# A change to a kernel

A Trainium2 kernel in raw Bass. Each change is traced through the code before it is run; then its result is given, and at the end why.

## The inputs

The reference program's inputs, by name, type and shape:

~~~text
L0_attn_x: float32 [16, 256, 128]
L0_attn_Wq: float32 [128, 128]
L0_attn_bq: float32 [128]
L0_attn_Wk: float32 [128, 32]
L0_attn_bk: float32 [32]
L0_attn_Wv: float32 [128, 32]
L0_attn_bv: float32 [32]
L0_attn_Wo: float32 [128, 128]
L0_attn_bo: float32 [128]
L0_attn_g1: float32 [128]
L0_attn_b1: float32 [128]
L0_attn_Wf1: float32 [128, 512]
L0_attn_bf1: float32 [512]
L0_attn_Wf2: float32 [512, 128]
L0_attn_bf2: float32 [128]
L0_attn_g2: float32 [128]
L0_attn_b2: float32 [128]
L0_ffn_gate_w: float32 [8, 128]
L0_ffn_w1: float32 [8, 448, 128]
L0_ffn_w2: float32 [8, 128, 448]
L0_ffn_w3: float32 [8, 448, 128]
~~~

## The kernel

This version passes the check below. Parts that the changes do not touch are left out, as marked.

~~~python
from contextlib import ExitStack
import numpy as np
import concourse.bass as bass
from concourse import mybir
P = 128
B, T, D = 16, 256, 128
NTOK = B * T
NT = NTOK // P
TPB = T // P
NH, NKV, HD = 16, 4, 8
G = NH // NKV
WIN = 32
NBLK = T // WIN
HALF = NBLK // 2
GW = G * WIN
assert HALF * GW == 512
DFF = 512
FC = DFF // P
E, FE = 8, 448
EC = 4
ESTRIDE = EC * P
FULL = 3 * P
REST = FE - FULL
WIDE = 7 * P
assert FULL + 2 * REST + FULL == WIDE
TILES = 6
MSTEPS = 12
SLOT_TILES = TILES * MSTEPS
assert SLOT_TILES >= (2 * NTOK + E * (P - 1)) // P
EPS = 1e-5
JITTER2 = 0.02
GROUPS_A = NT // 4
PAIRS = 2 * NT
CHUNKS = PAIRS // 8
QKV = (NH + 2 * NKV) * HD
VW = NKV * HD + NKV
NO_PAIR = 1e6
NEG = -1e30
UP_AT = {(MSTEPS, 0): (0, (0, 1)), (MSTEPS, 1): (0, (2, 3)), (MSTEPS, 2): (1, (0, 1)), (MSTEPS, 4): (1, (2, 3)),
         (MSTEPS + 1, 0): (2, (0, 1)), (MSTEPS + 1, 3): (2, (2, 3)),
         (MSTEPS + 2, 0): (3, (0, 1)), (MSTEPS + 2, 1): (3, (2, 3)), (MSTEPS + 2, 2): (4, (0, 1)), (MSTEPS + 2, 4): (4, (2, 3)),
         (MSTEPS + 3, 0): (5, (0, 1)), (MSTEPS + 3, 3): (5, (2, 3)),
         (MSTEPS + 4, 4): (6, (0, 1)), (MSTEPS + 4, 5): (6, (2, 3)),
         (MSTEPS + 6, 4): (7, (0, 1)), (MSTEPS + 6, 5): (7, (2, 3))}
DOWN_AT = {(MSTEPS, 3): 0, (MSTEPS, 5): 1, (MSTEPS + 1, 5): 2, (MSTEPS + 2, 3): 3, (MSTEPS + 2, 5): 4, (MSTEPS + 3, 5): 5,
           (MSTEPS + 5, 0): 6, (MSTEPS + 6, 6): 7}
FINISH_AT = {(MSTEPS, 5): 0, (MSTEPS + 1, 2): 1, (MSTEPS + 1, 5): 2, (MSTEPS + 2, 4): 3, (MSTEPS + 3, 1): 4, (MSTEPS + 3, 5): 5,
             (MSTEPS + 5, 4): 6, (MSTEPS + 6, 6): 7}
EXPERTS_AT = {(MSTEPS + 3, 4): 0, (MSTEPS + 4, 1): 1, (MSTEPS + 4, 3): 2, (MSTEPS + 4, 5): 3, (MSTEPS + 5, 1): 4, (MSTEPS + 5, 3): 5,
              (MSTEPS + 6, 4): 6, (MSTEPS + 6, 5): 7}
RESID_AT = {MSTEPS - 1: (), MSTEPS: (0, 1), MSTEPS + 1: (2, 3), MSTEPS + 2: (4,), MSTEPS + 3: (5,), MSTEPS + 4: (6,), MSTEPS + 5: (7,)}
def layer(nc, x, wqkv, bqkv, wo, bo, g1, b1, g2, b2, wf1, bf1, wf2, bf2, gate, w13, w2,
          ident, cosf, sinf, older, newer, qmask, vmask, tri, rev, tilegrid, iota, order, xn, ys, out):
    F32, F32R, BF16, I32 = mybir.dt.float32, mybir.dt.float32r, mybir.dt.bfloat16, mybir.dt.int32
    ALU, ACT, AX = mybir.AluOpType, mybir.ActivationFunctionType, mybir.AxisListType
    ds = bass.ds
    ctx = ExitStack()
    with ctx:
        def sb(name, shape, dt=F32):
            return ctx.enter_context(nc.sbuf_tensor(name, shape, dt))[:]
        def sem(name):
            return ctx.enter_context(nc.semaphore(name))
        x_sb = sb("x_sb", [P, NT, D])
        xn_sb = sb("xn_sb", [P, NT, D])
        h2T_sb = sb("h2T_sb", [P, NTOK])
        w13_sb = sb("w13_sb", [P, 3, WIDE])
        w2_sb = sb("w2_sb", [P, E * ESTRIDE])
        wqkv_sb = sb("wqkv_sb", [P, QKV])
        wg_sb = sb("wg_sb", [P, QKV + E])
        bqkv_sb = sb("bqkv_sb", [P, QKV])
        wo_sb = sb("wo_sb", [P, D])
        bo_sb = sb("bo_sb", [P, D])
        bf2_sb = sb("bf2_sb", [P, D])
        wf1_sb = sb("wf1_sb", [P, DFF])
        wf2_sb = sb("wf2_sb", [P, FC, D])
        cols_sb = sb("cols_sb", [P, 4 + FC])
        ident_sb = sb("ident_sb", [P, P])
        identb_sb = sb("identb_sb", [P, P], BF16)
        neg_sb = sb("neg_sb", [P, GW], BF16)
        older_sb = sb("older_sb", [P, WIN], I32)
        newer_sb = sb("newer_sb", [P, WIN])
        cos_sb = sb("cos_sb", [P, TPB * 160])
        sin_sb = sb("sin_sb", [P, TPB * 160])
        qmask_sb = sb("qmask_sb", [P, NKV])
        vmask_sb = sb("vmask_sb", [P, VW])
        tri_sb = sb("tri_sb", [P, P])
        ones_sb = sb("ones_sb", [P, P])
        rev_sb = sb("rev_sb", [P, E])
        grid_sb = sb("grid_sb", [P, SLOT_TILES * 7])
        iota_sb = sb("iota_sb", [P, P])
        order_sb = sb("order_sb", [P, PAIRS])
        hotlo = sb("hotlo", [P, 2, 8, P])
        hothi = sb("hothi", [P, 2, 8, SLOT_TILES])
        nhalf_sb = sb("nhalf_sb", [P, NT])
        eps_sb = sb("eps_sb", [P, NT])
        spare_sb = sb("spare_sb", [P, 10])
        stA = sb("stA", [P, 4, 6])
        mvA = sb("mvA", [P, NT, 2])
        veA = sb("veA", [P, 4])
        rsA = sb("rsA", [P, NT])
        vxn = sb("vxn", [P, NT])
        rs1 = sb("rs1", [P, NT])
        xnT = sb("xnT", [P, 2, 512])
        used = [0]
        def table(*shape):
            n = int(np.prod(shape))
            used[0] += n
            names = "abcd"[:len(shape)]
            flat = h2T_sb[:, used[0] - n:used[0]]
            return flat.rearrange(f"p ({' '.join(names)}) -> p {' '.join(names)}", **dict(zip(names, shape)))
        oh = table(2, NT, E)
        top = table(2, NT)
        tmp = table(2, NT, E)
        dist = table(2, NT, E)
        keep = table(2, NT, E)
        pick = table(NT)
        asum = table(NT, E)
        tot = table(NT, E)
        incl = table(NT, E)
        slotm = table(NT, E)
        cnt = sb("cnt", [P, 3, E])
        mult = sb("mult", [P, NT, 2])
        slotf = sb("slotf", [P, 2, NT])
        slothi = sb("slothi", [P, PAIRS])
        slotlo = sb("slotlo", [P, PAIRS])
        found = sb("found", [P, 2, SLOT_TILES])
        pair = sb("pair", [P, SLOT_TILES], I32)
        token = sb("token", [P, SLOT_TILES], I32)
        tef = sb("tef", [P, SLOT_TILES])
        te = sb("te", [P, SLOT_TILES], I32)
        te_row = sb("te_row", [P, SLOT_TILES], I32)
        qkb = sb("qkb", [P, TPB, 160])
        vb = sb("vb", [P, TPB, G, 32])
        ra = sb("ra", [P, TPB, 160])
        rb = sb("rb", [P, TPB, 160])
        qr = sb("qr", [P, TPB, P])
        kr = sb("kr", [P, TPB, G, 32])
        kT = sb("kT", [P, 2, G, WIN + T])
        qbd = sb("qbd", [P, 2, NBLK, NKV, WIN])
        vt = sb("vt", [P, T])
# ... lines 141 to 143 left out
        S = sb("S", [P, 2, 512])
# ... lines 145 to 165 left out
        bank = [ctx.enter_context(nc.psum_tensor(f"bank{i}", [P, 512], F32))[:] for i in range(8)]
# ... lines 167 to 204 left out
        N_SMALL = 19
        spare_column = {s: i for i, s in enumerate(("aggr_a", "stats_a", "older_psum", "x1_ready", "stats_2",
                                                    "bo_added"))}
        def spare_of(name):
            return spare_sb[:, spare_column[name]:spare_column[name] + 1]
        def wait_apart_dve(name, semaphore, value):
            nc.vector.wait_ge(semaphore, value)
            nc.vector.memset(spare_of(name), 0.0)
        def wait_apart_pool(name, semaphore, value):
            nc.gpsimd.wait_ge(semaphore, value)
            return nc.gpsimd.tensor_tensor(spare_of(name), eps_sb[:, 0:1], eps_sb[:, 0:1], ALU.add)
        def bc(ap, shape):
            return ap.broadcast_to(shape)
        def exists(b):
            return not isinstance(b, int) or 0 <= b < B
        def is_last(k):
            return isinstance(k, int) and k == B - 1
        def after_last(k):
            return isinstance(k, int) and k == B
        def within(j):
            return not isinstance(j, int) or j < SLOT_TILES
        def some(n):
            return not isinstance(n, int) or n > 0
# ... lines 228 to 247 left out
            def load_weights(n, p):
                row = sp.value_load(te_row[0:1, ds(3 * n + p, 1)], min_val=0, max_val=(E - 1) * P)
                if some(n):
                    sp.wait_ge(h3_psum, 3 * n + p - 2)
                sp.dma_start(w13_sb[:, p, :], w13[ds(row, P), :]).then_inc(weights_in[p], 16)
# ... lines 253 to 263 left out
            def load_pairs(i):
                sp.dma_start(yrow[:, i % 4], yv[:, 4 * i:4 * i + 4, :]).then_inc(pairs_in[i % 4], 16)
# ... lines 266 to 275 left out
        def _(pool):
# ... lines 277 to 282 left out
            def rstd_of_x(g):
                pool.wait_ge(aggr_a, g + 1)
                if some(g):
                    pool.wait_ge(rstd_a, g)
                nc.gpsimd.tensor_tensor(veA, mvA[:, 4 * g:4 * g + 4, 1], eps_sb[:, 0:4], ALU.add).then_inc(var_a, 1)
                pool.wait_ge(var_a, g + 1)
                nc.gpsimd.tensor_tensor(rsA[:, 4 * g:4 * g + 4], veA, nhalf_sb[:, 0:4], ALU.pow).then_inc(rstd_a, 1)
            def rstd_of_xn():
                pool.wait_ge(rstd_a, GROUPS_A)
                nc.gpsimd.tensor_tensor(vxn, mvA[:, :, 1], rsA, ALU.mult).then_inc(var_xn, 1)
                pool.wait_ge(var_xn, 1)
                nc.gpsimd.tensor_tensor(vxn, vxn, rsA, ALU.mult).then_inc(var_xn, 1)
                pool.wait_ge(var_xn, 2)
                nc.gpsimd.tensor_tensor(vxn, vxn, eps_sb, ALU.add).then_inc(var_xn, 1)
                pool.wait_ge(var_xn, 3)
                nc.gpsimd.tensor_tensor(rs1, vxn, nhalf_sb, ALU.pow).then_inc(rstd_1, 1)
# ... lines 299 to 302 left out
            def rstd2_of(b):
                pool.wait_ge(aggr_2, 2 * b + 2)
                nc.gpsimd.tensor_tensor(ve2, mv2[:, :, 1], eps_sb[:, 0:TPB], ALU.add).then_inc(var_2, 1)
                pool.wait_ge(var_2, b + 1)
                nc.gpsimd.tensor_tensor(rstd2, ve2, nhalf_sb[:, 0:TPB], ALU.pow).then_inc(rstd_2, 1)
            def gather_x(j):
                if j == 0:
                    pool.wait_ge(tokens_ready, 1)
                    pool.wait_ge(xn_stored, 16 * GROUPS_A)
                if j >= 3:
                    pool.wait_ge(xsT_psum, j - 2)
                nc.gpsimd.indirect_dma_start(
                    xsb[:, j % 3, :], None, xn, bass.IndirectOffsetOnAxis(ap=token[:, j:j + 1], axis=0)).then_inc(slots_in[j % 3], 16)
            def scatter_y(j):
                if j == 0:
                    pool.wait_ge(pairs_known, 1)
                pool.wait_ge(y_ready, j + 1)
                nc.gpsimd.indirect_dma_start(
                    ys, bass.IndirectOffsetOnAxis(ap=pair[:, j:j + 1], axis=0), ysb[:, j % 3, :], None,
                    bounds_check=2 * NTOK - 1, oob_is_err=False).then_inc(y_stored[j % 3], 16)
            def add_bo(b):
                rows = ds(b * TPB, TPB)
                if some(b):
                    wait_apart_pool("bo_added", bo_added, b)
                nc.gpsimd.tensor_tensor(xn_sb[:, rows, :], xn_sb[:, rows, :],
                                        bc(bo_sb.rearrange("p (a d) -> p a d", a=1), [P, TPB, D]), ALU.add).then_inc(bo_added, 1)
            def step(k, m=None):
                for i in range(TILES):
                    if m is not None and within(TILES * m + i + 3):
                        gather_x(TILES * m + i + 3)
                    if m is not None and some(TILES * m + i):
                        scatter_y(TILES * m + i - 1)
                    if i == 0 and exists(k - 3):
                        rstd2_of(k - 3)
                    if i == 3 and exists(k - 1):
                        add_bo(k - 1)
            for j in range(3):
                gather_x(j)
            for m in range(MSTEPS):
                step(m, m)
            scatter_y(SLOT_TILES - 1)
            def resid(i):
                group = slice(4 * i, 4 * i + 4)
                nc.gpsimd.tensor_tensor(x_sb[:, group, :], x_sb[:, group, :],
                                        bc(bf2_sb.rearrange("p (a d) -> p a d", a=1), [P, 4, D]), ALU.add).then_inc(resid_part, 1)
                pool.wait_ge(x1_ready, 2 * i + 2)
                pool.wait_ge(resid_part, i + 1)
                nc.gpsimd.tensor_tensor(x_sb[:, group, :], x_sb[:, group, :], xn_sb[:, group, 0:D], ALU.add).then_inc(resid_ready, 1)
            for k in range(MSTEPS, B + 3):
                step(k)
                for i in RESID_AT.get(k, ()):
                    resid(i)
        @block.vector
        def _(dve):
# ... lines 357 to 361 left out
            def stats_of_x(g):
                wait_apart_dve("aggr_a", aggr_a, g)
                for j in range(4):
                    last = nc.vector.bn_stats(stA[:, j, :], x_sb[:, 4 * g + j, :])
                last.then_inc(stats_a, 1)
                wait_apart_dve("stats_a", stats_a, g + 1)
                for j in range(4):
                    last = nc.vector.bn_aggr(mvA[:, 4 * g + j, :], stA[:, j, :])
                last.then_inc(aggr_a, 1)
            def normalise(g):
                dve.wait_ge(rstd_a, g + 1)
                for t in range(4 * g, 4 * g + 4):
                    last = nc.vector.tensor_scalar(xn_sb[:, t, 0:D], x_sb[:, t, :], mvA[:, t, 0:1], rsA[:, t:t + 1],
                                                   ALU.subtract, ALU.mult)
                last.then_inc(xn_ready, 1)
# ... lines 377 to 383 left out
            def values_T(b):
                dve.wait_ge(heads_psum, b + 1)
                if some(b):
                    dve.wait_ge(vbd_ready, b)
                nc.vector.transpose(vt, vp_bank[:, 0:T]).then_inc(vt_ready, 1)
            steps = [0]
            def link(*together):
                for ins in together:
                    steps[0] += 1
                    ins.then_inc(route_chain, 1)
                dve.wait_ge(route_chain, steps[0])
# ... lines 395 to 397 left out
            def per_tok(ap):
                return bc(ap.rearrange("p (t a) -> p t a", a=1), full)
            def per_exp(ap):
                return bc(ap.rearrange("p (a e) -> p a e", a=1), full)
# ... lines 402 to 435 left out
            def place(c):
                q, cols = c % 2, slice(8 * c, 8 * c + 8)
                if c >= 2:
                    dve.wait_ge(hot_used, c - 1)
                nc.vector.tensor_tensor(hotlo[:, q], bc(iota_sb.rearrange("p (a s) -> p a s", a=1), [P, 8, P]),
                                        bc(slotlo[:, cols].rearrange("p (j a) -> p j a", a=1), [P, 8, P]), ALU.is_equal)
                shape = [P, 8, SLOT_TILES]
                link(nc.vector.tensor_tensor(hothi[:, q], bc(iota_sb[:, 0:SLOT_TILES].rearrange("p (a s) -> p a s", a=1), shape),
                                             bc(slothi[:, cols].rearrange("p (j a) -> p j a", a=1), shape), ALU.is_equal))
                nc.vector.tensor_tensor(hothi[:, q], hothi[:, q], bc(order_sb[:, cols].rearrange("p (j a) -> p j a", a=1), shape),
                                        ALU.mult).then_inc(hot_ready, 1)
# ... lines 447 to 470 left out
            def pair_distances():
                link(nc.vector.scalar_tensor_tensor(tmp[:, 0], sc, -1.0, sc, ALU.mult, ALU.max))
                for c in range(2):
                    link(nc.vector.tensor_tensor(dist[:, c], per_tok(top[:, c, :]), sc, ALU.subtract))
                    link(nc.vector.tensor_tensor(tmp[:, 1], tmp[:, 0], per_tok(top[:, c, :]), ALU.max))
                    link(nc.vector.scalar_tensor_tensor(keep[:, c], tmp[:, 1], JITTER2, dist[:, c], ALU.mult, ALU.is_ge))
                link(nc.vector.tensor_tensor(tmp[:, 0], keep[:, 1], oh[:, 0], ALU.mult))
                link(nc.vector.tensor_tensor(keep[:, 1], keep[:, 1], tmp[:, 0], ALU.subtract))
                nc.vector.tensor_scalar(dist, dist, 0.0, None, ALU.max).then_inc(dist_ready, 1)
            def pair_weights():
                dve.wait_ge(route_exp, 1)
                link(nc.vector.tensor_tensor(tmp, dist, keep, ALU.mult))
                for c in range(2):
                    link(nc.vector.tensor_reduce(mult[:, :, c], tmp[:, c], AX.X, ALU.add))
                nc.vector.reciprocal(mult, mult).then_inc(mult_ready, 1)
            def add_bias(b):
                dve.wait_ge(qkv_scaled, b + 1)
                if some(b):
                    dve.wait_ge(heads_psum, b)
                rows = ds(b * TPB, TPB)
                nc.vector.tensor_tensor(qkb, qkv_sb[:, rows, 0:160],
                                        bc(bqkv_sb[:, 0:160].rearrange("p (a c) -> p a c", a=1), [P, TPB, 160]), ALU.add)
                nc.vector.tensor_tensor(vb, bc(qkv_sb[:, rows, 160:QKV].rearrange("p t (a c) -> p t a c", a=1), [P, TPB, G, 32]),
                                        bc(bqkv_sb[:, 160:QKV].rearrange("p (a b c) -> p a b c", a=1, b=1), [P, TPB, G, 32]),
                                        ALU.add).then_inc(qkv_biased, 1)
# ... lines 496 to 515 left out
            def values(b, p):
                dve.wait_ge(vt_ready, b + 1)
                if some(b - 1):
                    dve.wait_ge(pv_psum, b - 1)
                nc.vector.tensor_tensor(
                    vbd[:, p, 1:NBLK + 1, 0:NKV * HD], vt.rearrange("p (n c) -> p n c", n=NBLK),
                    bc(vmask_sb[:, 0:NKV * HD].rearrange("p (a c) -> p a c", a=1), [P, NBLK, NKV * HD]),
                    ALU.mult).then_inc(vbd_ready, 1)
            def value_steps(b, p):
                dve.wait_ge(vbd_ready, b + 1)
                if some(b - 1):
                    dve.wait_ge(pv_psum, b - 1)
                nc.vector.tensor_tensor(dv[:, p, :, 0:NKV * HD], vbd[:, p, 1:NBLK + 1, 0:NKV * HD],
                                        vbd[:, p, 0:NBLK, 0:NKV * HD], ALU.subtract).then_inc(dv_ready, 1)
            def shift(b, h):
                row = "p (a k) -> p a k"
                half = S[:, h].rearrange(row, k=WIN)
                dve.wait_ge(own_kept, 2 * b + h + 1)
                wait_apart_dve("older_psum", older_psum, 2 * b + h + 1)
                nc.vector.copy_predicated(half, bc(older_sb.rearrange("p (a k) -> p a k", a=1), [P, HALF * G, WIN]),
                                          bank[1].rearrange(row, k=WIN)).then_inc(chosen, 1)
                dve.wait_ge(chosen, 2 * b + h + 1)
                nc.vector.tensor_reduce(rmax[:, h], half, AX.X, ALU.max).then_inc(rowmax_ready, 1)
                dve.wait_ge(rowmax_ready, 2 * b + h + 1)
                nc.vector.tensor_tensor(half, half, bc(rmax[:, h].rearrange("p (a k) -> p a k", k=1), [P, HALF * G, WIN]),
                                        ALU.subtract).then_inc(shifted, 1)
            def weights_T(b, h):
                dve.wait_ge(exp_ready, b + 1)
                if some(b):
                    dve.wait_ge(pv_psum, b)
                    dve.wait_ge(pO_ready, b)
                nc.vector.transpose(pT[:, HALF * h:HALF * h + HALF].rearrange("p n g q -> p (n g q)"), S[:, h]).then_inc(pT_ready, 1)
            def newer_part(b):
                dve.wait_ge(pT_ready, 2 * b + 2)
                if some(b):
                    dve.wait_ge(pv_psum, b)
                nc.vector.tensor_tensor(pO.rearrange("p n g q -> p (n g) q"), pT.rearrange("p n g q -> p (n g) q"),
                                        bc(newer_sb.rearrange("p (a q) -> p a q", a=1), [P, NBLK * G, WIN]),
                                        ALU.mult).then_inc(pO_ready, 1)
            def norm(b):
                dve.wait_ge(pv_psum, b + 1)
                pv = turn_bank[:, 0:NBLK * VW].rearrange("p (n c) -> p n c", c=VW)
                nc.vector.reciprocal(rsum, pv[:, :, NKV * HD:VW]).then_inc(rsum_ready, 1)
                dve.wait_ge(rsum_ready, b + 1)
                nc.vector.tensor_tensor(
                    on.rearrange("p (n h d) -> p n h d", h=NKV, d=HD),
                    pv[:, :, 0:NKV * HD].rearrange("p n (h d) -> p n h d", d=HD),
                    bc(rsum.rearrange("p n (h a) -> p n h a", a=1), [P, NBLK, NKV, HD]), ALU.mult).then_inc(pv_normed, 1)
                dve.wait_ge(pv_normed, b + 1)
                nc.vector.transpose(outT, on).then_inc(outT_ready, 1)
            def residual(b):
                dve.wait_ge(wo_psum, b + 1)
                dve.wait_ge(bo_added, b + 1)
                rows = ds(b * TPB, TPB)
                nc.vector.tensor_tensor(xn_sb[:, rows, :], vp_bank[:, T:2 * T].rearrange("p (t d) -> p t d", t=TPB),
                                        xn_sb[:, rows, :], ALU.add).then_inc(x1_ready, 1)
                wait_apart_dve("x1_ready", x1_ready, b + 1)
                for t in range(TPB):
                    last = nc.vector.bn_stats(st2[:, t, :], xn_sb[:, ds(b * TPB + t, 1), 0:D].rearrange("p a d -> p (a d)"))
                last.then_inc(stats_2, 1)
                if some(b):
                    dve.wait_ge(h2_ready, b)
                wait_apart_dve("stats_2", stats_2, b + 1)
                for t in range(TPB):
                    nc.vector.bn_aggr(mv2[:, t, :], st2[:, t, :]).then_inc(aggr_2, 1)
            def h2_of(b):
                dve.wait_ge(rstd_2, b + 1)
                if some(b):
                    dve.wait_ge(h2T_psum, b)
                for t in range(TPB):
                    last = nc.vector.tensor_scalar(
                        h2[:, t, :], xn_sb[:, ds(b * TPB + t, 1), 0:D].rearrange("p a d -> p (a d)"),
                        mv2[:, t, 0:1], rstd2[:, t:t + 1], ALU.subtract, ALU.mult)
                last.then_inc(h2_ready, 1)
            def take_xsT(m, i, p):
                j = TILES * m + i
                dve.wait_ge(xsT_psum, j + 1)
                if some(j - 1):
                    dve.wait_ge(h3_psum, j - 1)
                nc.vector.tensor_copy(xsT[:, p, :], y_bank[:, D:D + P]).then_inc(xsT_ready, 1)
            def gated(m, i, p):
                j = TILES * m + i
                dve.wait_ge(h3_psum, j + 1)
                dve.wait_ge(silu_ready, j + 1)
                if some(j - 1):
                    dve.wait_ge(y_psum, j - 1)
                nc.vector.tensor_tensor(inter[REST:P, p, FULL:ESTRIDE], h1_bank[REST:P, FULL:ESTRIDE],
                                        act1[REST:P, p, FULL:ESTRIDE], ALU.mult)
                nc.vector.tensor_tensor(inter[:, p, 0:FULL], h3_bank[:, 0:FULL], act1[:, p, 0:FULL], ALU.mult).then_inc(inter_ready, 1)
            def add_experts(i):
                dve.wait_ge(resid_ready, i + 1)
                if i < 6:
                    dve.wait_ge(ff_added, i + 1)
                dve.wait_ge(pairs_in[i % 4], 16 * (i // 4 + 1))
                for c in range(2):
                    for t in range(4 * i, 4 * i + 4):
                        last = nc.vector.scalar_tensor_tensor(
                            x_sb[:, t, :], yrow[:, i % 4, t % 4, c * D:(c + 1) * D], mult[:, t, c:c + 1],
                            x_sb[:, t, :], ALU.mult, ALU.add)
                    last.then_inc((first_added, second_added)[c], 1)
                    dve.wait_ge((first_added, second_added)[c], i + 1)
            def finish(i):
                group = slice(4 * i, 4 * i + 4)
                dve.wait_ge(down_psum, i + 1)
                dve.wait_ge(resid_ready, i + 1)
                nc.vector.tensor_tensor(x_sb[:, group, :], bank[6 + i % 2].rearrange("p (t d) -> p t d", t=4),
                                        x_sb[:, group, :], ALU.add).then_inc(ff_added, 1)
            def step(k, p, m=None):
                def tile(i):
                    if m is not None and within(TILES * m + i + 1):
                        take_xsT(m, i + 1, (i + 1) % 2)
                    if m is not None:
                        gated(m, i, i % 2)
                def tail(i):
                    if (k, i) in FINISH_AT:
                        finish(FINISH_AT[k, i])
                    if (k, i) in EXPERTS_AT:
                        add_experts(EXPERTS_AT[k, i])
                def at(i):
                    if isinstance(k, int):
                        tail(i)
                tile(0)
                if exists(k - 1):
                    weights_T(k - 1, 0)
                    weights_T(k - 1, 1)
                    newer_part(k - 1)
                at(0)
                tile(1)
                if exists(k):
                    values(k, p)
                    value_steps(k, p)
                if exists(k + 1):
                    values_T(k + 1)
                if exists(k - 3):
                    h2_of(k - 3)
                at(1)
                tile(2)
                if exists(k):
                    shift(k, 0)
                at(2)
                tile(3)
                if exists(k):
                    shift(k, 1)
                at(3)
                tile(4)
                if exists(k + 2):
                    add_bias(k + 2)
                    rotate(k + 2)
                at(4)
                tile(5)
                if exists(k - 2):
                    residual(k - 2)
                if exists(k - 1):
                    norm(k - 1)
                at(5)
                at(6)
            dve.wait_ge(consts_set, 2)
            dve.wait_ge(mask_in, 32)
            take_xsT(0, 0, 0)
            step(0, 0, 0)
            pair_distances()
            step(1, 1, 1)
            pair_weights()
            step(2, 0, 2)
            with dve.Fori(0, (MSTEPS - 4) // 2) as i:
                step(2 * i + 3, 1, 2 * i + 3)
                step(2 * i + 4, 0, 2 * i + 4)
            step(MSTEPS - 1, 1, MSTEPS - 1)
            dve.wait_ge(mult_ready, 1)
            for k in range(MSTEPS, B + 3):
                step(k, k % 2)
        @block.scalar
        def _(act):
            act.dma_start(ident_sb, ident).then_inc(gate_in, 16)
            act.dma_start(wqkv_sb, wqkv).then_inc(gate_in, 16)
            act.dma_start(cols_sb[:, 0:1], g1).then_inc(gate_in, 16)
            act.dma_start(wg_sb[:, QKV:QKV + E], gate).then_inc(gate_in, 16)
            act.dma_start(older_sb, older).then_inc(mask_in, 16)
            act.dma_start(newer_sb, newer).then_inc(mask_in, 16)
            act.wait_ge(gate_in, 64)
            nc.scalar.activation(wg_sb[:, 0:QKV], wqkv_sb, ACT.Copy, scale=g1c).then_inc(wqkv_scaled, 1)
            def take_xnT(g):
                act.wait_ge(xnT_psum, g + 1)
                if some(g - 1):
                    act.wait_ge(qkv_psum, g - 1)
                nc.scalar.activation(xnT[:, g % 2, :], bank[g % 2], ACT.Copy).then_inc(xnT_ready, 1)
            def keep_qkv(g):
                act.wait_ge(qkv_psum, g + 1)
                for h in range(2):
                    last = nc.scalar.activation(
                        qkv_sb[:, 4 * g + 2 * h:4 * g + 2 * h + 2, :],
                        bank[2 + 2 * (g % 2) + h][:, 0:2 * (QKV + E)].rearrange("p (t c) -> p t c", t=2), ACT.Copy)
                last.then_inc(qkv_kept, 1)
            for g in range(GROUPS_A + 1):
                if g < GROUPS_A:
                    take_xnT(g)
                if g > 0:
                    keep_qkv(g - 1)
            act.wait_ge(qkv_kept, GROUPS_A)
            act.wait_ge(rstd_1, 1)
            for b in range(B):
                for t in range(TPB * b, TPB * b + TPB):
                    last = nc.scalar.activation(qkv_sb[:, t, 0:QKV], qkv_sb[:, t, 0:QKV], ACT.Copy, scale=rs1[:, t:t + 1])
                last.then_inc(qkv_scaled, 1)
            act.wait_ge(small_in, 16 * N_SMALL)
            def take_h2T(b):
                act.wait_ge(h2T_psum, b + 1)
                nc.scalar.activation(h2T_sb[:, ds(b * T, T)], turn_bank[:, 0:T], ACT.Identity, bias=b2c, scale=g2c
                                     ).then_inc(h2T_ready, 1)
            def take_keys(b, p):
                act.wait_ge(heads_psum, b + 1)
                if some(b - 1):
                    act.wait_ge(older_psum, 2 * (b - 1))
                for g in range(G):
                    rows = slice(g * 32, (g + 1) * 32)
                    last = nc.scalar.activation(kT[rows, p, g, WIN:WIN + T], turn_bank[rows, T:2 * T], ACT.Copy)
                last.then_inc(kT_ready, 1)
            def take_queries(b, p):
                for h in range(NKV):
                    last = nc.scalar.activation(qbd[:, p, :, h, :], turn_bank[:, 0:T].rearrange("p (n q) -> p n q", q=WIN),
                                                ACT.Copy, scale=qmask_sb[:, h:h + 1])
                last.then_inc(qbd_ready, 1)
            def keep_own(b, h):
                act.wait_ge(own_psum, 2 * b + h + 1)
                if some(b):
                    act.wait_ge(pT_ready, 2 * b)
                nc.scalar.activation(S[:, h], bank[0], ACT.Copy).then_inc(own_kept, 1)
            def exps(b):
                act.wait_ge(shifted, 2 * b + 2)
                nc.scalar.activation(S, S, ACT.Exp).then_inc(exp_ready, 1)
            def exp_of_distances():
                act.wait_ge(dist_ready, 1)
                nc.scalar.activation(dist, dist, ACT.Exp, scale=-1.0).then_inc(route_exp, 1)
            def silu(m, i, p):
                j = TILES * m + i
                act.wait_ge(h1_psum, j + 1)
                if some(j - 1):
                    act.wait_ge(inter_ready, j - 1)
                nc.scalar.activation(act1[REST:P, p, FULL:ESTRIDE], h1_bank[0:REST, FULL:ESTRIDE], ACT.Silu)
                nc.scalar.activation(act1[:, p, 0:FULL], h1_bank[:, 0:FULL], ACT.Silu).then_inc(silu_ready, 1)
            def take_y(m, i):
                act.wait_ge(y_psum, TILES * m + i + 1)
                if some(TILES // 3 * m + i // 3):
                    act.wait_ge(y_stored[i % 3], 16 * (TILES // 3 * m + i // 3))
                nc.scalar.activation(ysb[:, i % 3, :], y_bank[:, 0:D], ACT.Copy).then_inc(y_ready, 1)
            def gelu(i, chunks):
                if i == 3:
                    act.wait_ge(qkv_biased, B)
                for c in chunks:
                    act.wait_ge(up_psum, FC * i + c + 1)
                    if i >= 4:
                        act.wait_ge(down_psum, i - 3)
                    nc.scalar.activation(gT[i % 4][:, c, :], bank[4 + c % 2], ACT.Gelu, bias=cols_sb[:, 4 + c:5 + c]
                                         ).then_inc(gelu_ready, 1)
            def step(k, p, m=None):
                def gates(i):
                    if m is not None:
                        silu(m, i, i % 2)
                def products(i):
                    if m is not None and some(TILES * m + i + 1):
                        take_y(m, i)
                def tail(i):
                    if isinstance(k, int) and (k, i) in UP_AT:
                        gelu(*UP_AT[k, i])
                gates(0)
                products(-1)
                if exists(k):
                    keep_own(k, 0)
                tail(0)
                gates(1)
                products(0)
                if exists(k + 1):
                    take_keys(k + 1, 1 - p)
                tail(1)
                gates(2)
                products(1)
                if exists(k + 1):
                    take_queries(k + 1, 1 - p)
                if exists(k):
                    keep_own(k, 1)
                tail(2)
                gates(3)
                products(2)
                if exists(k - 3):
                    take_h2T(k - 3)
                tail(3)
                gates(4)
                products(3)
                tail(4)
                gates(5)
                if exists(k):
                    exps(k)
                products(4)
                tail(5)
            take_keys(0, 0)
            take_queries(0, 0)
            step(0, 0, 0)
            exp_of_distances()
            step(1, 1, 1)
            step(2, 0, 2)
            with act.Fori(0, (MSTEPS - 4) // 2) as i:
                step(2 * i + 3, 1, 2 * i + 3)
                step(2 * i + 4, 0, 2 * i + 4)
            step(MSTEPS - 1, 1, MSTEPS - 1)
            take_y(MSTEPS, -1)
            for k in range(MSTEPS, B + 3):
                step(k, k % 2)
        @block.tensor
        def _(pe):
            def transpose_xn(g):
                pe.wait_ge(xn_ready, g + 1)
                if some(g - 1):
                    pe.wait_ge(xnT_ready, g - 1)
                for j in range(4):
                    last = nc.tensor.transpose(bank[g % 2][:, j * P:(j + 1) * P], xn_sb[:, 4 * g + j, 0:D], ident_sb)
                last.then_inc(xnT_psum, 1)
            def qkv_and_gates(g):
                pe.wait_ge(xnT_ready, g + 1)
                if some(g - 1):
                    pe.wait_ge(qkv_kept, g - 1)
                for j in range(4):
                    last = nc.tensor.matmul(bank[2 + 2 * (g % 2) + j // 2][:, j % 2 * (QKV + E):(j % 2 + 1) * (QKV + E)],
                                            xnT[:, g % 2, j * P:(j + 1) * P], wg_sb, start=True, stop=True)
                last.then_inc(qkv_psum, 1)
            pe.wait_ge(gate_in, 64)
            transpose_xn(0)
            pe.wait_ge(wqkv_scaled, 1)
            for g in range(1, GROUPS_A + 1):
                if g < GROUPS_A:
                    transpose_xn(g)
                qkv_and_gates(g - 1)
            pe.wait_ge(small_in, 16 * N_SMALL)
            nc.tensor.matmul(bank[7][:, 0:QKV], bc(b1c, [P, P]), wqkv_sb, start=True, stop=True).then_inc(bias_psum, 1)
            pe.wait_ge(consts_set, 1)
            pe.wait_ge(pairs_ready, 1)
            flat = asum.rearrange("p t e -> p (t e)")
            nc.tensor.matmul(bank[6][:, 0:256], tri_sb, flat, start=True, stop=True)
            nc.tensor.matmul(bank[6][:, 256:512], ones_sb, flat, start=True, stop=True).then_inc(ranks_psum, 1)
            for c in range(CHUNKS):
                pe.wait_ge(hot_ready, c + 1)
                for i in range(8):
                    last = nc.tensor.matmul(bank[5][:, 0:SLOT_TILES], hotlo[:, c % 2, i, :], hothi[:, c % 2, i, :],
                                            start=(c == 0 and i == 0), stop=(c == CHUNKS - 1 and i == 7))
                last.then_inc(hot_used, 1)
            def heads(b):
                pe.wait_ge(rope_ready, b + 1)
                if some(b - 2):
                    pe.wait_ge(pv_normed, b - 2)
                if some(b - 3):
                    pe.wait_ge(x1_ready, b - 3)
                for t in range(TPB):
                    cols = slice(t * P, (t + 1) * P)
                    nc.tensor.transpose(turn_bank[:, cols], qr[:, t, :], ident_sb)
                    nc.tensor.transpose(turn_bank[:, T + t * P:T + (t + 1) * P], kr[:, t].rearrange("p g c -> p (g c)"), ident_sb)
                    last = nc.tensor.transpose(vp_bank[:, cols], vb[:, t].rearrange("p g c -> p (g c)"), ident_sb)
                last.then_inc(heads_psum, 1)
            def own_scores(b, p, h):
                if h == 0:
                    pe.wait_ge(qbd_ready, b + 1)
                    pe.wait_ge(kT_ready, b + 1)
                if some(2 * b + h):
                    pe.wait_ge(own_kept, 2 * b + h)
                for i in range(HALF):
                    n = HALF * h + i
                    last = nc.tensor.matmul(bank[0][:, i * GW:(i + 1) * GW], qbd[:, p, n].rearrange("p h q -> p (h q)"),
                                            kT[:, p, :, (n + 1) * WIN:(n + 2) * WIN], start=True, stop=True)
                last.then_inc(own_psum, 1)
            def older_scores(b, p, h):
                if some(2 * b + h):
                    pe.wait_ge(chosen, 2 * b + h)
                for i in range(HALF):
                    n = HALF * h + i
                    if n == 0:
                        last = nc.tensor.matmul(bank[1][:, 0:GW], identb_sb, neg_sb, start=True, stop=True)
                    else:
                        last = nc.tensor.matmul(bank[1][:, i * GW:(i + 1) * GW], qbd[:, p, n].rearrange("p h q -> p (h q)"),
                                                kT[:, p, :, n * WIN:(n + 1) * WIN], start=True, stop=True)
                last.then_inc(older_psum, 1)
            def transpose_h2(b):
                pe.wait_ge(h2_ready, b + 1)
                if some(b):
                    pe.wait_ge(h2T_ready, b)
                for t in range(TPB):
                    last = nc.tensor.transpose(turn_bank[:, t * P:(t + 1) * P], h2[:, t, :], ident_sb)
                last.then_inc(h2T_psum, 1)
# ... lines 901 to 909 left out
                        nc.tensor.matmul(to, pT[:, n].rearrange("p g q -> p (g q)"), vbd[:, p, n, :], start=True, stop=False)
                    last = nc.tensor.matmul(to, pO[:, n].rearrange("p g q -> p (g q)"), dv[:, p, n, :], start=(n == 0), stop=True)
                if quarter == 3:
                    last.then_inc(pv_psum, 1)
            def project(b, vt_out):
                pe.wait_ge(outT_ready, b + 1)
                pe.wait_ge(vt_ready, vt_out)
                if some(b):
                    pe.wait_ge(x1_ready, b)
                for t in range(TPB):
                    last = nc.tensor.matmul(vp_bank[:, T + t * P:T + (t + 1) * P], outT[:, t * P:(t + 1) * P], wo_sb,
                                            start=True, stop=True)
                last.then_inc(wo_psum, 1)
            def expert_of(j):
                return pe.value_load(te[0:1, ds(j, 1)], min_val=0, max_val=(E - 1) * ESTRIDE)
            def transpose_xs(m, i):
                j = TILES * m + i
                pe.wait_ge(slots_in[i % 3], 16 * (TILES // 3 * m + i // 3 + 1))
                if some(j):
                    pe.wait_ge(xsT_ready, j)
                if some(j - 2):
                    pe.wait_ge(y_ready, j - 2)
                nc.tensor.transpose(y_bank[:, D:D + P], xsb[:, i % 3, :], ident_sb).then_inc(xsT_psum, 1)
            def up_products(m, i, p):
                j = TILES * m + i
                pe.wait_ge(xsT_ready, j + 1)
                pe.wait_ge(weights_in[i % 3], 16 * (TILES // 3 * m + i // 3 + 1))
                if some(j):
                    pe.wait_ge(silu_ready, j)
                    pe.wait_ge(inter_ready, j)
                for c in range(WIDE // P):
                    to = h1_bank if c < EC else h3_bank
                    last = nc.tensor.matmul(to[:, c % EC * P:(c % EC + 1) * P], w13_sb[:, i % 3, c * P:(c + 1) * P], xsT[:, p, :],
                                            start=True, stop=True)
                    if c == EC - 1:
                        last.then_inc(h1_psum, 1)
                last.then_inc(h3_psum, 1)
            def down_product(m, i, p, xsT_out, at):
                j = TILES * m + i
                pe.wait_ge(inter_ready, j + 1)
                pe.wait_ge(xsT_ready, xsT_out)
                if some(j):
                    pe.wait_ge(y_ready, j)
                for c in range(EC):
                    last = nc.tensor.matmul(y_bank[:, 0:D], inter[:, p, c * P:(c + 1) * P], w2_sb[:, ds(at + c * P, P)],
                                            start=(c == 0), stop=(c == EC - 1))
                last.then_inc(y_psum, 1)
            def up(i, chunks=range(FC)):
                pe.wait_ge(h2T_ready, 2 * i + 2)
                for c in chunks:
                    if FC * i + c >= 2:
                        pe.wait_ge(gelu_ready, FC * i + c - 1)
                    elif c == 0:
                        pe.wait_ge(silu_ready, SLOT_TILES)
                    else:
                        pe.wait_ge(inter_ready, SLOT_TILES)
                    nc.tensor.matmul(bank[4 + c % 2], wf1_sb[:, c * P:(c + 1) * P], h2T_sb[:, i * 512:(i + 1) * 512],
                                     start=True, stop=True).then_inc(up_psum, 1)
            def down(i):
                pe.wait_ge(gelu_ready, FC * i + FC)
                if i >= 2:
                    pe.wait_ge(ff_added, i - 1)
                elif i == 1:
                    pe.wait_ge(y_ready, SLOT_TILES)
                for t in range(4):
                    for c in range(FC):
                        last = nc.tensor.matmul(bank[6 + i % 2][:, t * D:(t + 1) * D], gT[i % 4][:, c, t * P:(t + 1) * P],
                                                wf2_sb[:, c, :], start=(c == 0), stop=(c == FC - 1))
                last.then_inc(down_psum, 1)
            def step(k, p, m=None):
                def tile_up(i):
                    if m is not None and i > 0 and within(TILES * m + i):
                        up_products(m, i, i % 2)
                        if within(TILES * m + i + 1):
                            transpose_xs(m, i + 1)
                    if m is not None:
                        if i == 0 and some(m):
                            expert[-1] = expert_of(TILES * m - 1)
                        if 0 < i < TILES:
                            expert[i] = expert_of(TILES * m + i)
                def tile_down(i):
                    if m is not None and i == 0:
                        expert[0] = expert_of(TILES * m)
                    if m is not None and some(TILES * m + i + 1):
                        down_product(m, i, i % 2, TILES * m + i + 3 if within(TILES * m + i + 2) else SLOT_TILES,
                                     expert[i])
                def tail(i):
                    if isinstance(k, int) and (k, i) in UP_AT:
                        up(*UP_AT[k, i])
                    if isinstance(k, int) and (k, i) in DOWN_AT:
                        down(DOWN_AT[k, i])
                expert = {}
                tile_up(0)
                if exists(k):
                    own_scores(k, p, 0)
                if exists(k + 1):
                    heads(k + 1)
                tile_down(-1)
                tail(0)
                tile_up(1)
                if exists(k):
                    older_scores(k, p, 0)
                tile_down(0)
                tail(1)
                tile_up(2)
                if exists(k):
                    own_scores(k, p, 1)
                tile_down(1)
                tail(2)
                tile_up(3)
                if exists(k):
                    older_scores(k, p, 1)
                if exists(k + 1):
                    pe.wait_ge(kT_ready, k + 2)
                    pe.wait_ge(qbd_ready, k + 2)
                elif exists(k - 2):
                    pe.wait_ge(pv_normed, k - 1)
                if exists(k - 3):
                    transpose_h2(k - 3)
                tile_down(2)
                tail(3)
                tile_up(4)
                if exists(k - 1):
                    attend(k - 1, 1 - p, 0, k - 2)
                tile_down(3)
                if exists(k - 1):
                    attend(k - 1, 1 - p, 1, k - 2)
                tail(4)
                tile_up(5)
                if exists(k - 2):
                    project(k - 2, k + 2 if exists(k + 1) else B)
                if exists(k - 1):
                    attend(k - 1, 1 - p, 2, k - 2)
                tile_down(4)
                if exists(k - 1):
                    attend(k - 1, 1 - p, 3, k - 2)
                tail(5)
                if m is not None:
                    tile_up(TILES)
                tail(6)
            heads(0)
            pe.wait_ge(kT_ready, 1)
            pe.wait_ge(qbd_ready, 1)
            pe.wait_ge(pool_consts, 1)
            pe.wait_ge(experts_ready, 1)
            pe.wait_ge(w2_in, 16)
            pe.wait_ge(inter_cleared, 1)
            transpose_xs(0, 0)
            up_products(0, 0, 0)
            transpose_xs(0, 1)
            step(0, 0, 0)
            step(1, 1, 1)
            step(2, 0, 2)
            with pe.Fori(0, (MSTEPS - 4) // 2) as i:
                step(2 * i + 3, 1, 2 * i + 3)
                step(2 * i + 4, 0, 2 * i + 4)
            step(MSTEPS - 1, 1, MSTEPS - 1)
            down_product(MSTEPS - 1, TILES - 1, (SLOT_TILES - 1) % 2, SLOT_TILES, expert_of(SLOT_TILES - 1))
            for k in range(MSTEPS, B + 3):
                step(k, k % 2)
def constants():
    f32 = np.float32
    p = np.arange(P)
    half = HD // 2
    theta = (1.0 / 10000.0 ** (np.arange(half, dtype=f32) / f32(half))).astype(f32)
    pos = np.arange(T, dtype=f32)
    freqs = np.outer(pos, theta).astype(f32)
    c, s = np.cos(freqs).astype(f32), np.sin(freqs).astype(f32)
    cosf = np.tile(np.concatenate([c, c], 1), (1, 20)).reshape(TPB, P, 160).transpose(1, 0, 2).reshape(P, -1)
    sinf = np.tile(np.concatenate([-s, s], 1), (1, 20)).reshape(TPB, P, 160).transpose(1, 0, 2).reshape(P, -1)
    older = (np.arange(WIN)[None, :] > (p % WIN)[:, None]).astype(np.int32)
    newer = (np.arange(WIN)[None, :] >= (p % WIN)[:, None]).astype(f32)
    qmask = np.where((p // HD % NKV)[:, None] == np.arange(NKV), 1.0 / np.sqrt(f32(HD)), 0.0).astype(f32)
    col = np.concatenate([np.repeat(np.arange(NKV), HD), np.arange(NKV)])
    vmask = ((p // WIN)[:, None] == col).astype(f32)
    tri = (p[:, None] < p[None, :]).astype(f32)
    rev = np.broadcast_to(E - np.arange(E), (P, E)).astype(f32)
    grid = np.broadcast_to(P * np.arange(SLOT_TILES)[:, None], (P, SLOT_TILES, 7)).reshape(P, -1).astype(f32)
    iota = np.broadcast_to(p, (P, P)).astype(f32)
    order = (np.arange(2)[:, None] + 2 * P * np.arange(NT)[None, :] + 1).reshape(1, PAIRS) + 2 * p[:, None]
    return {"iota": iota, "order": order.astype(f32), "ident": np.eye(P, dtype=f32), "cosf": cosf, "sinf": sinf, "older": older, "newer": newer, "qmask": qmask,
            "vmask": vmask, "tri": tri, "rev": rev, "tilegrid": grid}
def laid_out(i):
    def rows(v):
        return np.broadcast_to(v, (P, v.shape[0]))
# ... lines 1095 to 1117 left out
def kernel(**inputs):
# ... lines 1119 to 1124 left out
    for name, a in arrays.items():
        a = np.ascontiguousarray(a)
        feeds[f"in_{name}"] = a
        aps[name] = nc.dram_tensor(f"in_{name}", a.shape, mybir.dt.from_np(a.dtype), kind="ExternalInput").ap()
    for name, shape in (("xn", (NTOK, D)), ("ys", (2 * NTOK, D))):
        aps[name] = nc.dram_tensor(f"scratch_{name}", shape, mybir.dt.float32, kind="Internal").ap()
    aps["out"] = nc.dram_tensor("out_dram", (NTOK, D), mybir.dt.float32, kind="ExternalOutput").ap()
# ... lines 1132 to 1135 left out
~~~

## The check

Each version is built for the chip and then run in the instruction-level simulator with its race detector on. The run must end, and the outputs must be finite and agree with the reference within bounds. A version can fail by a data race, a semaphore race, a deadlock, NaN or inf, wrong values, a read of memory that it has not written, or a refusal by the build. The simulator fills memory that was never written with NaN and refuses most reads of bytes that still belong to an earlier tile.

## Change 1, to the kernel above

~~~diff
--- before.py
+++ after.py
@@ -36,18 +36,15 @@
 VW = NKV * HD + NKV
 NO_PAIR = 1e6
 NEG = -1e30
-UP_AT = {(MSTEPS, 0): (0, (0, 1)), (MSTEPS, 1): (0, (2, 3)), (MSTEPS, 2): (1, (0, 1)), (MSTEPS, 4): (1, (2, 3)),
-         (MSTEPS + 1, 0): (2, (0, 1)), (MSTEPS + 1, 3): (2, (2, 3)),
-         (MSTEPS + 2, 0): (3, (0, 1)), (MSTEPS + 2, 1): (3, (2, 3)), (MSTEPS + 2, 2): (4, (0, 1)), (MSTEPS + 2, 4): (4, (2, 3)),
-         (MSTEPS + 3, 0): (5, (0, 1)), (MSTEPS + 3, 3): (5, (2, 3)),
-         (MSTEPS + 4, 4): (6, (0, 1)), (MSTEPS + 4, 5): (6, (2, 3)),
-         (MSTEPS + 6, 4): (7, (0, 1)), (MSTEPS + 6, 5): (7, (2, 3))}
-DOWN_AT = {(MSTEPS, 3): 0, (MSTEPS, 5): 1, (MSTEPS + 1, 5): 2, (MSTEPS + 2, 3): 3, (MSTEPS + 2, 5): 4, (MSTEPS + 3, 5): 5,
-           (MSTEPS + 5, 0): 6, (MSTEPS + 6, 6): 7}
-FINISH_AT = {(MSTEPS, 5): 0, (MSTEPS + 1, 2): 1, (MSTEPS + 1, 5): 2, (MSTEPS + 2, 4): 3, (MSTEPS + 3, 1): 4, (MSTEPS + 3, 5): 5,
-             (MSTEPS + 5, 4): 6, (MSTEPS + 6, 6): 7}
-EXPERTS_AT = {(MSTEPS + 3, 4): 0, (MSTEPS + 4, 1): 1, (MSTEPS + 4, 3): 2, (MSTEPS + 4, 5): 3, (MSTEPS + 5, 1): 4, (MSTEPS + 5, 3): 5,
-              (MSTEPS + 6, 4): 6, (MSTEPS + 6, 5): 7}
+UP_AT = {(MSTEPS, 0): (0, (0, 1)), (MSTEPS, 1): (0, (2, 3)), (MSTEPS + 1, 0): (1, (0, 1)), (MSTEPS + 1, 1): (1, (2, 3)),
+         (MSTEPS + 2, 0): (2, (0, 1)), (MSTEPS + 2, 1): (2, (2, 3)), (MSTEPS + 3, 0): (3, (0, 1)), (MSTEPS + 3, 1): (3, (2, 3)),
+         (MSTEPS + 4, 0): (4, (0, 1)), (MSTEPS + 4, 1): (4, (2, 3)), (MSTEPS + 5, 5): (5, (0, 1)), (MSTEPS + 5, 6): (5, (2, 3)),
+         (MSTEPS + 6, 0): (6, (0, 1)), (MSTEPS + 6, 1): (6, (2, 3)), (MSTEPS + 6, 4): (7, (0, 1)), (MSTEPS + 6, 5): (7, (2, 3))}
+DOWN_AT = {(MSTEPS, 4): (0,), (MSTEPS + 1, 4): (1,), (MSTEPS + 2, 4): (2,), (MSTEPS + 3, 4): (3,), (MSTEPS + 4, 5): (4,),
+           (MSTEPS + 6, 6): (5, 6, 7)}
+FINISH_AT = {(MSTEPS, 5): (0,), (MSTEPS + 1, 5): (1,), (MSTEPS + 2, 5): (2,), (MSTEPS + 3, 5): (3,), (MSTEPS + 5, 4): (4,),
+             (MSTEPS + 6, 6): (5, 6, 7)}
+EXPERTS_AT = {(MSTEPS + 4, 2): (0,), (MSTEPS + 4, 4): (1,), (MSTEPS + 5, 2): (2,), (MSTEPS + 6, 3): (3, 4), (MSTEPS + 6, 5): (5, 6, 7)}
 RESID_AT = {MSTEPS - 1: (), MSTEPS: (0, 1), MSTEPS + 1: (2, 3), MSTEPS + 2: (4,), MSTEPS + 3: (5,), MSTEPS + 4: (6,), MSTEPS + 5: (7,)}
 def layer(nc, x, wqkv, bqkv, wo, bo, g1, b1, g2, b2, wf1, bf1, wf2, bf2, gate, w13, w2,
           ident, cosf, sinf, older, newer, qmask, vmask, tri, rev, tilegrid, iota, order, xn, ys, out):
@@ -604,7 +601,7 @@
                 nc.vector.tensor_tensor(inter[:, p, 0:FULL], h3_bank[:, 0:FULL], act1[:, p, 0:FULL], ALU.mult).then_inc(inter_ready, 1)
             def add_experts(i):
                 dve.wait_ge(resid_ready, i + 1)
-                if i < 6:
+                if i < 4:
                     dve.wait_ge(ff_added, i + 1)
                 dve.wait_ge(pairs_in[i % 4], 16 * (i // 4 + 1))
                 for c in range(2):
@@ -627,10 +624,10 @@
                     if m is not None:
                         gated(m, i, i % 2)
                 def tail(i):
-                    if (k, i) in FINISH_AT:
-                        finish(FINISH_AT[k, i])
-                    if (k, i) in EXPERTS_AT:
-                        add_experts(EXPERTS_AT[k, i])
+                    for group in EXPERTS_AT.get((k, i), ()):
+                        add_experts(group)
+                    for group in FINISH_AT.get((k, i), ()):
+                        finish(group)
                 def at(i):
                     if isinstance(k, int):
                         tail(i)
@@ -997,7 +994,8 @@
                     if isinstance(k, int) and (k, i) in UP_AT:
                         up(*UP_AT[k, i])
                     if isinstance(k, int) and (k, i) in DOWN_AT:
-                        down(DOWN_AT[k, i])
+                        for group in DOWN_AT[k, i]:
+                            down(group)
                 expert = {}
                 tile_up(0)
                 if exists(k):
~~~

### Trace

1. The hunks, in order.
- UP_AT: moves `up(i, chunks)` on PE and `gelu(i, chunks)` on ACT. It touches banks 4 and 5, `gT[i % 4]`, `h2T_sb`, `up_psum` and `gelu_ready`. One key is now `(MSTEPS + 5, 6): (5, (2, 3))`.
- DOWN_AT: values become tuples. It touches banks 6 and 7 and `down_psum`; groups 5, 6 and 7 all sit at (MSTEPS + 6, 6).
- FINISH_AT and EXPERTS_AT: values become tuples. They touch `x_sb`, `ff_added`, `first_added` and `second_added`.
- `add_experts`: the wait on `ff_added` now applies for `i < 4` instead of `i < 6`.
- DVE `tail`: loops over the tuples, experts before finish.
- PE `tail`: loops over the DOWN_AT tuple.

2. UP_AT coverage. With MSTEPS = 12 the keys are (12,0),(12,1) for group 0, (13,0),(13,1) for 1, (14,0),(14,1) for 2, (15,0),(15,1) for 3, (16,0),(16,1) for 4, (17,5),(17,6) for 5, (18,0),(18,1) for 6 and (18,4),(18,5) for 7. Each group has both chunk pairs, in ascending order. The last k is B + 2 = 18, so every k is visited.

3. First trip, k = 12. PE reaches `tail(0)` and runs up(0,(0,1)). It needs `h2T_ready >= 2`, long met, then `silu_ready >= 72` for c = 0 and `inter_ready >= 72` for c = 1. The expert work of ACT and DVE ends before their step 12 tails, so both are met. `up_psum` goes to 2. ACT `tail(0)` runs gelu(0,(0,1)) with waits 1 and 2, and `gelu_ready` reaches 2. At `tail(1)` c = 2 waits `gelu_ready >= 1` and c = 3 waits 2; both counters reach 4. down(0) at (12,4) waits `gelu_ready >= 4`, met by ACT's tail(1). finish(0) at DVE (12,5) waits `down_psum >= 1` and `resid_ready >= 1`. Pool issues resid(0) after its step 12, which needs `x1_ready >= 2`, long met. No cycle there.

4. Middle trips. up(1) to up(4) need `h2T_ready` 4, 6, 8 and 10. take_h2T(9) runs in ACT's k = 12, so the value is present by k = 16. gelu(3) waits `qkv_biased >= 16`; add_bias(15) runs at k = 13, before k = 15. gelu(4) waits `down_psum >= 1`, with down(0) at k = 12. down(2) waits `ff_added >= 1`, down(3) waits 2 and down(4) at (16,5) waits 3; finish(0), (1) and (2) sit at (12,5), (13,5) and (14,5). down(1) waits `y_ready >= 72`, met once the last `take_y` before ACT's k = 12 has run. After k = 16, `up_psum` and `gelu_ready` are both 20 and `down_psum` is 5.

5. Does heads on PE at k = 13, ahead of up(1), depend on DVE's finish? heads(14) needs `rope_ready >= 15`, `pv_normed >= 12` and `x1_ready >= 11`. The named calls rotate(14), norm(11) and residual(10) fall in DVE's k = 12, where finish(0) waits on PE's (12,4). PE's (12,4) comes before heads(14), so that does not close a loop. The body of `rotate` is left out.

6. Group 5. PE step ends with `tail(5)`, then `if m is not None: tile_up(TILES)`, then `tail(6)`. At (17,5) it runs up(5,(0,1)), which needs `h2T_ready >= 12` and `gelu_ready >= 19` and 20; all are met. `up_psum` reaches 22. At (17,6) it runs up(5,(2,3)), waiting `gelu_ready >= 21` and then 22.

7. Does ACT visit the same places? ACT's `step` calls `tail(0)`, `tail(1)`, `tail(2)`, `tail(3)`, `tail(4)` and, after `products(4)`, `tail(5)`. It ends there; the printed body has no `tail(6)`. In the old table every UP_AT key had i from 0 to 5, so nothing was skipped. In the new table (17,6) is present and ACT never looks it up. Hence gelu(5,(2,3)) is never issued.

8. The counts from there. At (17,5) ACT runs gelu(5,(0,1)): waits on `up_psum >= 21` and 22 with `down_psum >= 2`, both satisfied, and `gelu_ready` becomes 22. PE's up(5,(2,3)) passes its waits of 21 and 22 and brings `up_psum` to 24. ACT goes to k = 18. `exists(18)` is false, and the calls before `tail(0)` have no work. `tail(0)` is gelu(6,(0,1)), whose first wait is `act.wait_ge(up_psum, FC * i + c + 1)` = 25.

9. PE at k = 18. `tile_up(0)` does nothing, own_scores and heads are skipped, and `tail(0)` calls up(6,(0,1)). `h2T_ready >= 14` is met by take_h2T(13) at ACT's k = 16. For c = 0, FC * 6 + 0 = 24 >= 2, so it waits `gelu_ready >= 24 - 1` = 23. The value is 22. Only `gelu` among the printed lines increments `gelu_ready`, on ACT, and ACT's program is parked on `up_psum >= 25`. Only `up` on PE increments `up_psum`, and PE's next increment lies behind its own wait for 23. Neither wait can be met on any schedule.

10. DVE afterwards. At k = 18 it reaches (18,6), where finish(5) waits `down_psum >= 6`. down(5) is at PE's (18,6), behind the stuck up(6), so DVE stays too. `h2_of(15)` can run, yet `transpose_h2(15)` on PE cannot.

11. The relaxed wait `i < 4`. add_experts(4) runs at (18,3) after finish(4) at (17,4), both read and write `x_sb` tiles 16 to 19, and no `ff_added >= 5` wait stands between them. Is that a same-engine hazard ahead of the hang? The Trainium skill's vector engine page says a same-engine read after write needs a semaphore or an intervening Vector instruction. add_experts(3) comes between them at the same point. It issues Vector instructions after finish(4) and waits `first_added >= 4` and `second_added >= 4`, increments of Vector instructions later than finish(4) on a strict FIFO queue. This does not stand as a certain fault.

12. Experts before finish for groups 5, 6 and 7. add_experts ends with a wait on `second_added >= i + 1`, so finish(i) reads settled sums. The stores that must follow both lie in left-out lines of the sync block, so which of the two they await cannot be seen. finish(5) never starts its write, so a store that is too early would meet no racing write from it.

13. PE's loop over (5, 6, 7) would wait `ff_added` 4, 5 and 6, with finish(5) ahead of down(7). That order is workable by itself and is not reached.

14. Weighing. The certain fault is the entry at index 6, which PE's `tail(6)` serves and ACT never serves. PE waits for `gelu_ready` 23 while ACT waits for `up_psum` 25, on every schedule. The traced waits before k = 18 close, and the possible weakness in the output stores is unseen and ranks lower. The forecast is a deadlock between PE and ACT at the start of step 18.

Verdict before the run: it deadlocks (chance of passing: 2 in 100).

### Result

The version deadlocked.

~~~text
DeadlockException: Deadlock detected!
simulate(): machine quiescent with 13 timeline(s) still parked — deadlock:
  Core 0: PE waits for ACT, ACT waits for PE.
  The program has branches, so an instruction said to be still to come may never run.
  Core 0: PE is stuck at I-6276 (Matmult, kernel.py:963): gelu_ready (Sem190) is 22 and must be >= 23. ACT I-3240 (Activation, kernel.py:765) would add 1, but comes 1 instruction after I-3239, where ACT is stuck; 7 more instructions would add to it.
  Core 0: ACT is stuck at I-3239 (EventSemaphore, just before kernel.py:765): up_psum (Sem189) is 24 and must be >= 25. PE I-6276 (Matmult, kernel.py:963) would add 1, but PE is stuck at it; 7 more instructions would add to it.
  Core 0: SP is stuck at I-238 (DMACopy, kernel.py:270): ff_added (Sem192) is 5 and must be >= 6. DVE I-2552 (TensorTensor, kernel.py:618) would add 1, but comes 1 instruction after I-2551, where DVE is stuck; 2 more instructions would add to it.
  Core 0: PL is stuck at I-6366 (EventSemaphore, just after kernel.py:304): barrier_Pool_Activation_PE_DVE_SP_gather (Sem96) is 0 and must be >= 4. PE I-6359 (Drain, just after kernel.py:973) would add 1, but comes 66 instructions after I-6276, where PE is stuck; 3 more instructions would add to it.
  Core 0: DVE is stuck at I-2551 (EventSemaphore, just before kernel.py:618): down_psum (Sem191) is 5 and must be >= 6. PE I-6315 (Matmult, kernel.py:973) would add 1, but comes 30 instructions after I-6276, where PE is stuck
~~~

## Trying a fix

Step 7 found it: `(MSTEPS + 5, 6)` has no ACT visit, and steps 8 and 9 give the message's pair, PE on `gelu_ready` 22 of 23, ACT on `up_psum` 24 of 25. ACT's `step` must visit index 6, as PE's does, so the new table stays whole.

~~~diff
--- before.py
+++ after.py
@@ -805,4 +805,5 @@
                 products(4)
                 tail(5)
+                tail(6)
             take_keys(0, 0)
             take_queries(0, 0)
~~~

With `tail(6)`, gelu(5,(2,3)) raises `gelu_ready` to 24 at k = 17, so up(6) and then up(7) can run. down(5), down(6) and down(7) wait for `ff_added` 4, 5 and 6; finish(5) follows down(5) and precedes down(7), so they alternate freely. The remaining risk is the late stores: SP was seen waiting for `ff_added` 6, which makes it likely that each store awaits its finish. Passing is likely. Chance of passing: 90 in 100.

The patched version passed the check.

The run confirms that the added `tail(6)` lets the program end with right values; the patched version was not run on a chip. It cures the fault, adds no waits but those of the missing `gelu` call and gives up no part of the change. The forecast about the stores guessed at left-out lines. The `i < 4` hunk was never tested alone.

## Why change 1 failed

The deciding rule comes from the code: an engine issues only the keys that its own `step` looks up. The old `UP_AT` stopped at index 5, which both engines visit, and that protected the pairing of `up` with `gelu`. No other `UP_AT` key has index 6, so the added line issues nothing else. The version with the fault would hang on a chip too, because the printed code raises `gelu_ready` only in `gelu` and `up_psum` only in `up`, and every increment still to come is behind one of the two stuck waits; the Trainium skill's page on debugging hangs names unsatisfiable semaphore waits as a cause.

The trace in hindsight. Steps 7, 8 and 9 decided it, and they hold against the message. Step 10's downstream wait in finish(5) is in the message too.

Step 5 leaned on the left-out body of `rotate`; the run reached k = 18, so no cycle arose there. Step 12 left the stores open: the message shows an SP DMACopy waiting for `ff_added` 6, likely an output store. The relaxed `i < 4` wait of step 11 and the order in step 12 stand unchanged in the patched version, which passed the check.

To carry over. When a schedule table shared by several engines gains a new key, check that the step function of every engine that serves the table looks up that index, and recount the paired semaphores at the next group.
